# A change to a kernel

A Trainium2 kernel in Tile. Each change is traced through the code before it is run; then its result is given, and at the end why.

## The inputs

From the reference program:

~~~python
kernel_name = 'mk_adaln_d2_jaxref_r8_4f40ed'
~~~

The reference program's inputs, by name, type and shape:

~~~text
L0_attn_x: float32 [16, 512, 128]
L0_attn_w_attn: float32 [128, 384]
L0_attn_w_proj: float32 [128, 128]
L0_ffn_W_r: float32 [128, 128]
L0_ffn_W_k: float32 [128, 128]
L0_ffn_W_v: float32 [128, 128]
L0_ffn_mu_r: float32 [128]
L0_ffn_mu_k: float32 [128]
L0_c: float32 [16, 128]
L0_wmod: float32 [128, 768]
L1_attn_Wq: float32 [128, 128]
L1_attn_Wk: float32 [128, 128]
L1_attn_Wv: float32 [128, 128]
L1_attn_Wg: float32 [128, 128]
L1_attn_Wo: float32 [128, 128]
L1_attn_gn_w: float32 [128]
L1_attn_gn_b: float32 [128]
L1_ffn_Wqkv: float32 [384, 128]
L1_ffn_bqkv: float32 [384]
L1_ffn_Wo: float32 [128, 128]
L1_ffn_bo: float32 [128]
L1_ffn_g1: float32 [128]
L1_ffn_be1: float32 [128]
L1_ffn_g2: float32 [128]
L1_ffn_be2: float32 [128]
L1_ffn_Wg: float32 [8, 128]
L1_ffn_W1: float32 [8, 128, 512]
L1_ffn_b1: float32 [8, 512]
L1_ffn_W2: float32 [8, 512, 128]
L1_ffn_b2: float32 [8, 128]
L1_c: float32 [16, 128]
L1_wmod: float32 [128, 768]
~~~

## The kernel

This version passes the check below. Parts that the changes do not touch are left out, as marked.

~~~python
import math
from contextlib import ExitStack
from itertools import repeat
import numpy as np
import concourse.bass as bass
import concourse.tile as tile
from concourse import mybir
from concourse._compat import with_exitstack
from concourse.masks import make_identity
F32 = mybir.dt.float32
BF16 = mybir.dt.bfloat16
U32, I32 = mybir.dt.uint32, mybir.dt.int32
AF = mybir.ActivationFunctionType
ALU = mybir.AluOpType
AX = mybir.AxisListType
P = 128
B, T, C = 16, 512, 128
NH, HD = 16, 8
MH, MD = 4, 32
NE, DF = 8, 512
NFC = DF // P
NBLK = 16
CH = 32
NCH = T // CH
NG = T // P
NC = P // CH
HV = HD + 1
RG, RH = 4, 4
GRP = 8
DUO = 2 * B
WIDTH = 5
SPACE, SPACE2 = 10.0, 4.0
NX = WIDTH + 1
LATE = 12
LANDING = 4.5
RATE, DELAY = 230.0, 2.2
EARLY = 9
NTILE, NW, NIN, NHID = 7, 5, 6, 3
NBANK = 8
NVAL, NATT = 3, 2
ND = P // DUO
LN_EPS = 1e-5
DEN_EPS = 1e-6
NEG = -1e30
TS = 2 * P
REGION = B * T + TS
SPARE = NE * REGION
ROUTED = [2] * (NBLK // 2 - 1) + [1, 1]
PICKS = [0, 1] + [4] * (NBLK // 2 - 3) + [2, 0]
MOST, MOST_G = max(PICKS), 4 * max(ROUTED)
NPAIR = B * T // TS - sum(PICKS)
NROW = 7
NSLOT = NPAIR + NE - 1
NPART = NPAIR * 2
R_RES, R_X, R_LOG, R_G, R_ID, R_END = np.cumsum([0, C, C, NE, C, 1]).tolist()
E_W1, E_W2, E_B1, E_B2, E_END = np.cumsum([0, DF, DF, NFC, 1]).tolist()
NONE = 1 << 20
V_MUR, V_MUK, V_GNW, V_GNB, V_BQ, V_BK, V_BV, V_BO, V_G1, V_BE1, V_G2, V_BE2 = range(12)
NVEC = 12
NMOD = 7
NGATE = NMOD - 1
# ... lines 62 to 70 left out
) = np.cumsum(
    [
        0, P, RH * HV, RH, CH, NE, P, P, 4 * NBLK, NSLOT, NPART, NE, MOST * NE, MOST * NE, MOST * NE,
        3, 1, 2 * T, 2 * T,
    ]
).tolist()
def constants():
    f32 = np.float32
    c = np.zeros((P, K_END), f32)
    r = np.arange(P)
    c[:, K_BLK : K_BLK + P] = r[:, None] // HD == r[None, :] // HD
    c[:, K_OWN : K_OWN + RH * HV] = r[:, None] % RH == np.arange(RH * HV)[None, :] // HV
    c[:, K_HEAD : K_HEAD + RH] = r[:, None] % RH == np.arange(RH)[None, :]
    c[:, K_CAUSAL : K_CAUSAL + CH] = r[:, None] % CH <= np.arange(CH)[None, :]
    c[:, K_RANK : K_RANK + NE] = NE - np.arange(NE, dtype=f32)
    same = r[:, None] % DUO // B == r[None, :] % DUO // B
    c[:, K_MASK : K_MASK + P] = np.where(same, f32(0.0), f32(NEG))
    time = np.arange(T).reshape(NC, NG, CH).transpose(1, 0, 2).ravel()
    inv_freq = f32(1.0) / f32(10000.0) ** (np.arange(0, HD, 2, dtype=f32) / f32(HD))
    freqs = inv_freq[r % (RH * HD) // RH % (HD // 2)][:, None] * time.astype(f32)[None, :]
    head = r // (RH * HD) * RH + r % RH
    gamma = 1.0 - 2.0 ** (-5.0 - head.astype(np.float64))
    decay = gamma[:, None] ** (time.astype(np.float64) - T // 2)[None, :]
    for a, by in enumerate((decay * HD**-0.5, 1.0 / decay)):
        c[:, K_COS + a * T : K_COS + (a + 1) * T] = np.cos(freqs) * by
        c[:, K_SIN + a * T : K_SIN + (a + 1) * T] = np.sin(freqs) * by
# ... lines 97 to 111 left out
class Chain:
    def __init__(self, steps, ready, rank, of=None):
        self.steps, self.ready, self.rank, self.of = steps, ready, rank, of
        self.next, self.parts, self.ended = "", 0, False
    def start(self, until):
        at = self.ready
        if self.next:
            at = max(at, until.get(self.next[0], 0.0))
        return at, self.next.endswith("-"), self.rank, self.ready
def queued(chains, apart, width, rank=lambda n: n, now=[0.0], side=(), behind=0):
    chains, whole, begin, free = iter(chains), [], 0.0, 0.0
    running = [Chain(steps, 0.0, -1) for steps in side]
# ... lines 124 to 163 left out
def tile_adaln(ctx: ExitStack, tc: tile.TileContext, x, wa, wb, vec, wex, const, out):
    nc = tc.nc
    mm = nc.tensor.matmul
    tt, ts = nc.vector.tensor_tensor, nc.vector.tensor_scalar
    stt = nc.vector.scalar_tensor_tensor
    cp = ctx.enter_context(tc.tile_pool(name="const", bufs=1))
    dp = ctx.enter_context(tc.tile_pool(name="dram", bufs=1, space=bass.MemoryType.DRAM))
    token_rows = dp.tile([B * T, R_LOG], F32, name="token_rows")
    sorted_rows = dp.tile([SPARE + TS, R_END], F32, name="sorted_rows")
    mod_rows = dp.tile([B, NMOD * C], F32, name="mod_rows")
    blocks = ExitStack()
    ap = blocks.enter_context(tc.tile_pool(name="causal", bufs=1))
    wa_sb = ap.tile([P, A_END - A_ATTN], F32, name="wa_sb")
    wa_mod = ap.tile([P, A_ATTN], F32, name="wa_mod")
    trig = ap.tile([P, K_END - K_COS], F32, name="trig")
    vec_sb = cp.tile([P, NVEC], F32, name="vec_sb")
    con = cp.tile([P, K_COS], F32, name="con")
    wb_mod = ap.tile([P, B_Q], F32, name="wb_mod")
    wb_sb = cp.tile([P, B_END - B_Q], F32, name="wb_sb")
    wk = blocks.enter_context(tc.tile_pool(name="work", bufs=1))
    rp = blocks.enter_context(tc.tile_pool(name="rec", bufs=1))
    p1 = blocks.enter_context(tc.tile_pool(name="ps1", bufs=1, space=bass.MemoryType.PSUM))
    def bank_at(n):
        return p1.tile([P, T], F32, tag=f"bank{n}", name="bank")
    def own(b, shape, tag, bufs=1):
        return wk.tile(shape, F32, tag=f"{tag}{b % WIDTH}", name=tag, bufs=bufs)
    def of_set(a, shape, tag):
        return wk.tile(shape, F32, tag=f"{tag}_{a}", name=tag, bufs=1)
    def work(tag, b, bufs=1):
        return own(b, [P, T], tag, bufs)
    free_values, free_sets, now = [], [], [0.0]
    free_banks = list(range(NBANK))
    def taken(free):
        yield ""
        while not free:
            yield "D0.5"
        return free.pop(0)
    held = {}
    def banks(n):
        yield ""
        while len(free_banks) < n:
            yield "D0.5"
        got = []
        for _ in range(n):
            at = free_banks.pop(0)
            t = bank_at(at)
            held[id(t)] = (at, t)
            got.append(t)
        return got
    def bank():
        (t,) = yield from banks(1)
        return t
    def back(*tiles):
        for t in tiles:
            free_banks.append(held.pop(id(t))[0])
    X, here, done = {}, {}, set()
    def loaded(b):
        X[b] = wk.tile([P, NG, C], F32, tag=f"x{b % NX}", name="x", bufs=1)
        nc.sync.dma_start(out=X[b], in_=x[b].rearrange("(g p) c -> p g c", p=P))
    def after(flag):
        yield ""
        while flag not in done:
            yield "D0.5"
    def landed_at(what):
        yield ""
        while what not in here:
            yield "D0.5"
        yield "D%.1f" % max(0.0, here[what] - now[0])
    order = ExitStack()
# ... lines 233 to 247 left out
    def wa_col(at, n=C):
        return wa_sb[:, at - A_ATTN : at - A_ATTN + n]
    def wb_col(at, n=C):
        return wb_sb[:, at - B_Q : at - B_Q + n]
    def wcol(sb, at, n=C):
        return sb[:, at : at + n]
    def v(i):
        return vec_sb[:, i : i + 1]
    def groups(t):
        return t.rearrange("p (g m) -> p g m", m=P)
    blk = wcol(con, K_BLK)
    own_head = wcol(con, K_OWN, RH * HV)
    causal = wcol(con, K_CAUSAL, CH)
    mask = wcol(con, K_MASK)
    mu = vec_sb[:, V_MUR : V_MUK + 1]
    ident = cp.tile([P, P], F32, name="ident")
    lneps = cp.tile([P, 1], F32, name="lneps")
    eps4 = cp.tile([P, NG], F32, name="eps4")
    power = cp.tile([P, NG], F32, name="power")
    avg = cp.tile([P, P], F32, name="avg")
    cen = cp.tile([P, P], F32, name="cen")
    keep = rp.tile([P, RH * HV, NCH], F32, name="keep")
    omu = cp.tile([P, 2], F32, name="omu")
    gain = cp.tile([P, C], F32, name="gain")
    wvt = cp.tile([P, C], F32, name="wvt")
    wv1 = cp.tile([P, C], F32, name="wv1")
    cen_h = cp.tile([P, P], F32, name="cen_h")
    wrot = ap.tile([P, 2, P], F32, name="wrot")
    wend = ap.tile([P, 3, C], F32, name="wend")
    v_heads, v_chunks, states, values, v_rows = [], [], [], [], []
    for n in range(NVAL):
        v_heads.append(rp.tile([P, NCH, RH, RG * HV], F32, name=f"v_heads{n}"))
        v_chunks.append(rp.tile([P, NG, 2, NH * HV], F32, name=f"v_chunks{n}"))
        values.append(rp.tile([P, NG, NH, HV], F32, name=f"values{n}"))
        v_rows.append(dp.tile([CH, NCH, NH * HV], F32, name=f"v_rows{n}"))
    for n in range(NATT):
        states.append(rp.tile([P, RG, RH * HV, NCH], F32, name=f"states{n}"))
    def blanks():
        yield "G1.4"
        make_identity(nc, ident)
        nc.gpsimd.memset(lneps, LN_EPS)
        nc.gpsimd.memset(eps4, LN_EPS)
        nc.gpsimd.memset(power, -0.5)
        yield "G1.8"
        for t in values:
            nc.gpsimd.memset(t, 1.0)
        done.add("values")
        yield "G0.8"
        nc.gpsimd.memset(keep, 1.0)
        nc.gpsimd.memset(keep[:, :, 0:1], 0.0)
        for n in range(NATT):
            yield "G2.0"
            nc.gpsimd.memset(states[n], 0.0)
            free_sets.append(n)
        yield "G0.2"
        nc.gpsimd.memset(avg, 1.0 / C)
    def blank_values():
        for n in range(NVAL):
            yield "V1.1"
            nc.vector.memset(v_chunks[n], 0.0)
            yield "V2.1"
            nc.vector.memset(v_heads[n], 0.0)
            yield from after("values")
            free_values.append(n)
    mods = [cp.tile([P, 6, B], F32, name=f"mod{n}") for n in range(2)]
    mod0, mod1 = mods
    def modulation(n, sb, lands):
        yield "D%.1f" % lands
        yield "A0.3"
        ct = sb[:, 0:B]
        sg = cp.tile([P, B], F32, name=f"mod{n}_sg")
# ... lines 319 to 323 left out
        for i in range(6):
            mm(
                ps[:, i * B : (i + 1) * B],
                lhsT=sb[:, B + i * C : B + (i + 1) * C],
# ... lines 328 to 335 left out
        for i in (1, 4):
            ts(m[:, i, :], m[:, i, :], 1.0, None, ALU.add)
        done.add(f"mod{n}")
        yield "V0.8"
        for i in (2, 5):
            g = m[:, i, :]
            sign = cp.tile([P, B], F32, name=f"mod{n}_s{i}")
            ts(sign, g, 0.0, 2.0, ALU.is_ge, ALU.mult)
            ts(sign, sign, -1.0, None, ALU.add)
            size = cp.tile([P, B], F32, name=f"mod{n}_a{i}")
            stt(size, g, -1.0, g, ALU.mult, ALU.max)
            stt(g, size, 0.25, sign, ALU.max, ALU.mult)
    def gates():
        yield [modulation(0, wa_mod, 4.5), modulation(1, wb_mod, 9.0)]
        yield "V0.6"
        ts(omu, mu, -1.0, 1.0, ALU.mult, ALU.add)
        gbe2 = cp.tile([P, B], F32, name="gbe2")
        ts(gbe2, mod1[:, 5, :], v(V_BE2), None, ALU.mult)
        gg2 = cp.tile([P, B], F32, name="gg2")
        ts(gg2, mod1[:, 5, :], v(V_G2), None, ALU.mult)
        shift = cp.tile([P, B], F32, name="shift")
        ts(shift, mod1[:, 3, :], v(V_BO), None, ALU.add)
        of_entry = (mod0[:, 2], mod0[:, 5], mod1[:, 2], gbe2, mod1[:, 4], shift, gg2)
        got = yield from banks(2)
        yield "P1.6"
        for n, m in enumerate(of_entry):
            nc.tensor.transpose(got[n // 4][0:B, n % 4 * C : (n % 4 + 1) * C], m, ident)
        yield "V1.2"
        mod_sb = of_set(NATT - 1, [P, RG, T], "sc").rearrange("p r t -> p (r t)")[0:B, 0 : NMOD * C]
        for n, ps in enumerate(got):
            at = slice(4 * n * C, min(NMOD, 4 * n + 4) * C)
            nc.vector.tensor_copy(mod_sb[:, at], ps[0:B, 0 : at.stop - at.start])
        back(*got)
        yield "S0.5"
        nc.sync.dma_start(out=mod_rows, in_=mod_sb)
        here["rows"] = now[0] + 2.5
        done.add("omu")
        yield "D20.0"
        for n in range(GRP):
            yield "S0.5"
            nc.sync.dma_start(out=gain[n * B : (n + 1) * B], in_=mod_rows[:, NGATE * C :])
    def end_weights():
        yield "D10.5"
        yield "V0.6"
        nc.vector.tensor_copy(wend[:, 0], wa_col(A_PROJ))
        ts(wend[:, 1], wa_col(A_V), 0.5, None, ALU.mult)
        ts(wend[:, 2], wb_mod[:, B_O : B_O + C], 0.5, None, ALU.mult)
        done.add("wend")
    def turned_weights():
        yield "D20.0"
        yield "V0.9"
        tt(cen, ident, avg, ALU.subtract)
        wrot_v = wrot.rearrange("p a (r d) -> p (a r) d", d=RH * HD)
        wqk = wb_col(B_Q, 2 * C).rearrange("p (n d) -> p n d", d=RH * HD)
        half = RH * HD // 2
        ts(wrot_v[:, :, 0:half], wqk[:, :, half:], -1.0, None, ALU.mult)
        nc.vector.tensor_copy(wrot_v[:, :, half:], wqk[:, :, 0:half])
        ts(cen_h, blk, -1.0 / HD, None, ALU.mult)
        tt(cen_h, cen_h, ident, ALU.add)
        ps = yield from bank()
        yield "P0.4"
        nc.tensor.transpose(ps[:, 0:C], wb_col(B_V), ident)
        yield "V0.3"
        nc.vector.tensor_copy(wvt, ps[:, 0:C])
        yield "P0.5"
        mm(ps[:, C : 2 * C], lhsT=wvt, rhs=cen_h, start=True, stop=True)
        yield "V0.3"
        nc.vector.tensor_copy(wv1, ps[:, C : 2 * C])
        back(ps)
        done.add("turned")
    def apart(group, inst):
        tc.declare_no_dep(inst, group=group, reason="rows of different tokens")
        tc.add_to_no_dep_group(group, inst)
# ... lines 409 to 430 left out
    def turned(xn, b, m, i, dst, parts):
        ps = yield from bank()
        yield "P0.9"
        for g in range(NG):
            nc.tensor.transpose(parts(ps)[:, g], xn[:, g, :], ident)
        yield "A0.8"
        nc.scalar.activation(
            dst, ps, AF.Identity, bias=m[:, i, b : b + 1], scale=m[:, i + 1, b : b + 1]
        )
        back(ps)
    def norm(b, m, i, dst, parts):
        xn = groups(work("q", b))
        yield from normed(b, xn)
        yield from after("mod0" if m is mod0 else "mod1")
        yield from turned(xn, b, m, i, dst, parts)
    by_time = token_rows.rearrange("(g p s) k -> s p g k", s=B, p=P)
    def closing_weights(b, w):
        yield from landed_at("rows")
        yield "S0.6"
        nc.sync.dma_start(
            out=w.rearrange("p n c -> p (n c)"),
            in_=mod_rows[b : b + 1, 0 : NGATE * C].to_broadcast([P, NGATE * C]),
        )
        yield "D4.0"
        yield from after("wend")
        yield "G1.0"
        nc.gpsimd.tensor_tensor(w[:, 0:3], w[:, 0:3], wend, ALU.mult)
        done.add(("w", b))
    def spread(t):
        return t.rearrange("p (g c s) -> p c g s", g=NG, c=NC)
    def at_chunk(ch):
        return ch % NG * NC + ch // NG
    def by_token(ps, src, w):
        for g in range(NG):
            mm(
                groups(ps)[:, g, :],
                lhsT=groups(src)[:, g, :],
                rhs=w,
                start=True,
                stop=True,
            )
    def spread_values(b, h, wv, a):
        vt = values[a]
        here.pop(("chunks", a), None)
        here.pop(("heads", a), None)
        v_ps = yield from bank()
        yield "P1.0"
        by_token(v_ps, h, wv)
        yield "A0.6"
        nc.scalar.copy(
            vt.rearrange("p g n k -> p (g n) k")[:, :, 0:HD],
            v_ps.rearrange("p (n d) -> p n d", d=HD),
        )
        back(v_ps)
        yield Begun([handed_out(a)])
    def handed_out(a):
        vt, vh, vc, vr = values[a], v_heads[a], v_chunks[a], v_rows[a]
        rows = vt.rearrange("p g n k -> p g (n k)")
        yield "S0.6"
        nc.sync.dma_start(
            out=vr.rearrange("s (c g) k -> c s (g k)", c=NC), in_=rows.rearrange("p g k -> p (g k)")
        )
        lands = now[0] + 3.6
        yield "S2.6"
        for c in range(NC):
            at = slice(c * CH, (c + 1) * CH)
            nc.sync.dma_start(out=vc[at, :, c % 2], in_=rows[at])
        here["chunks", a] = now[0] + 5.0
        yield "D%.1f" % max(0.0, lands - now[0] - 2.6)
        yield "S2.6"
        for n in range(RH):
            nc.sync.dma_start(
                out=vh[n * CH : (n + 1) * CH, :, n],
                in_=vr[:, :, n * RG * HV : (n + 1) * RG * HV],
            )
        here["heads", a] = now[0] + 5.0
    def masked(a, k):
        t = of_set(a, [P, NCH, RH, CH], "kh")
        for n in range(RH):
            nc.scalar.activation(
                t[:, :, n, :],
                k.rearrange("p (n s) -> p n s", s=CH),
                AF.Copy,
                scale=con[:, K_HEAD + n : K_HEAD + n + 1],
            )
        return t
    def attended(b, own_values, q, k):
        vh, vc = v_heads[own_values], v_chunks[own_values]
        own_set = yield from taken(free_sets)
        state, o_ps = states[own_set], []
        sc = of_set(own_set, [P, RG, T], "sc")
        def states_before():
            kt_ps = yield from bank()
            yield "P0.7"
            for g in range(NG):
                nc.tensor.transpose(groups(kt_ps)[:, g, :], groups(k)[:, g, :], ident)
            yield "V0.7"
            kt = work("h", b)
            nc.vector.tensor_copy(kt, kt_ps)
            back(kt_ps)
            yield from landed_at(("chunks", own_values))
            d_ps = yield from banks(2)
            for g in range(NG):
                yield "P0.35"
                for r in range(RG):
                    for n in range(2):
                        rows = slice(n * 64, (n + 1) * 64)
                        mm(
                            d_ps[n][r * 32 : (r + 1) * 32, 0 : 2 * NG * RH * HV].rearrange(
                                "p (c g j) -> p c g j", c=2, g=NG
                            )[:, :, g],
                            lhsT=groups(kt)[rows, g, r * 32 : (r + 1) * 32],
                            rhs=vc[rows, g].rearrange("p c (m k) -> p (c m) k", m=RH)[
                                :, :, r * HV : (r + 1) * HV
                            ],
                            start=True,
                            stop=True,
                        )
            added = of_set(own_set, [P, RH * HV, NCH], "added")
            for n in range(2):
                yield "V0.65"
                tt(
                    added.rearrange("p j c -> p c j")[:, n * NCH // 2 : (n + 1) * NCH // 2, :],
                    d_ps[n][:, 0 : 2 * NG * RH * HV].rearrange("p (c j) -> p c j", j=RH * HV),
                    own_head.unsqueeze(1).to_broadcast([P, NCH // 2, RH * HV]),
                    ALU.mult,
                )
            back(*d_ps)
            yield "V1.35"
            nc.vector.tensor_tensor_scan(
                added.rearrange("p j n -> p (j n)"),
                keep.rearrange("p j n -> p (j n)"),
                added.rearrange("p j n -> p (j n)"),
                0.0,
                ALU.mult,
                ALU.add,
            )
            yield [copied(n, added) for n in range(2)]
        def copied(n, sums):
            yield "G1.5" if n else "A1.4"
            for r in range(n, RG, 2):
                rows = slice(r * 32, (r + 1) * 32)
                copy = nc.gpsimd.tensor_copy if n else nc.scalar.copy
                copy(state[rows, r], sums[rows])
        def within_chunks():
            yield "A2.7"
            kh = masked(own_set, k)
            by_block = q.rearrange("p (n s) -> p n s", s=CH)
            past = []
            def causal_only(rr, st_ps):
                yield "V1.3"
                for r, t in enumerate(st_ps):
                    tt(
                        sc[:, 2 * rr + r].rearrange("p (n t) -> p n t", t=CH),
                        t.rearrange("p (n t) -> p n t", t=CH),
                        causal.unsqueeze(1).to_broadcast([P, NCH, CH]),
                        ALU.mult,
                    )
                back(*st_ps)
                yield ""
                past.append(rr)
            for rr in range(2):
                s_ps = yield from banks(2)
                yield "P1.4"
                for n in range(NG):
                    for c in range(NC):
                        for r in range(2):
                            rows = slice((2 * rr + r) * 32, (2 * rr + r + 1) * 32)
                            at = at_chunk(n * NC + c)
                            mm(
                                groups(s_ps[r])[c * CH : (c + 1) * CH, n],
                                lhsT=by_block[rows, at],
                                rhs=kh[rows, at].rearrange("p m s -> p (m s)"),
                                start=True,
                                stop=True,
                            )
                yield "A1.2"
                for r in range(2):
                    nc.scalar.copy(sc[:, 2 * rr + r], s_ps[r])
                back(*s_ps)
                st_ps = yield from banks(2)
                yield "P1.25"
                for r in range(2):
                    for n in range(NG):
                        nc.tensor.transpose(
                            groups(st_ps[r])[:, n], groups(sc[:, 2 * rr + r])[:, n], ident
                        )
                yield Begun([causal_only(rr, st_ps)])
            yield ""
            while not past:
                yield "D0.1"
            yield from landed_at(("heads", own_values))
            o_ps.extend((yield from banks(2)))
            for r in range(RG):
                while len(past) <= r // 2:
                    yield "D0.1"
                yield "P0.45"
                for n in range(2):
                    for c, a in turns:
                        g = 2 * a + n
                        k0 = (n * RG + r) * RH * HV
                        mm(
                            o_ps[a][c * CH : (c + 1) * CH, k0 : k0 + RH * HV],
                            lhsT=groups(sc[:, r])[:, g, c * CH : (c + 1) * CH],
                            rhs=vh[:, g * NC + c, :, r * HV : (r + 1) * HV],
                            start=n == 0 and r == 0,
                            stop=False,
                            skip_group_check=True,
                        )
        turns = [(c, (c + d) % 2) for d in range(2) for c in range(NC)]
        yield [states_before(), within_chunks()]
        for n in range(2):
            yield "P1.2"
            for c, a in turns:
                ch = (2 * a + n) * NC + c
                if ch:
                    mm(
                        o_ps[a][c * CH : (c + 1) * CH, n * NH * HV : (n + 1) * NH * HV],
                        lhsT=q.rearrange("p (n s) -> p n s", s=CH)[:, at_chunk(ch)],
                        rhs=state[:, :, :, ch - 1].rearrange("p r j -> p (r j)"),
                        start=False,
                        stop=n == 1,
                        skip_group_check=True,
                    )
        free_values.append(own_values)
        free_sets.append(own_set)
        return o_ps, [o[:, 0 : 2 * NH * HV].rearrange("p (n k) -> p n k", k=HV) for o in o_ps]
    def closed(b, y, w, finish):
        y_ps = yield from bank()
        yield "P0.7"
        for g in range(NG):
            nc.tensor.transpose(groups(y_ps)[:, g, :], groups(y)[:, g, :], ident)
        yt = work("h", b)
        yield from finish(yt, y_ps)
        yield from after(("w", b))
        pr = yield from bank()
        yield "P1.1"
        by_token(pr, yt, w)
        yield "V0.8"
        xb = X[b].rearrange("p g c -> p (g c)")
        tt(xb, xb, pr, ALU.add)
        back(pr)
    def next_entry(b):
        yield "S0.6"
        loaded(b)
        here["x", b] = now[0] + 4.5
    def linear_attention(b):
        w = own(b, [P, NGATE, C], "gated")
        yield Begun([closing_weights(b, w)] + [next_entry(b + 1)] * (WIDTH <= b < B - 1))
        yield from landed_at(("x", b))
        h = work("h", b)
        yield from norm(b, mod0, 0, h, spread)
        own_values = yield from taken(free_values)
        qk = [work(tag, b) for tag in "qk"]
        def queries_and_keys():
            qk_ps = yield from banks(2)
            yield "P1.9"
            for a in range(2):
                mm(qk_ps[a], lhsT=wa_col(A_ATTN + a * C), rhs=h, start=True, stop=True)
            yield [positive(a, qk_ps[a]) for a in range(2)]
        def positive(a, ps):
            yield "A1.3"
            t = qk[a]
            nc.scalar.activation(t, ps, AF.Relu, scale=-1.0)
            nc.scalar.activation(t, t, AF.Exp, scale=-1.0)
            yield "V0.7"
            stt(t, ps, 0.0, t, ALU.max, ALU.add)
            back(ps)
        yield [
            queries_and_keys(),
            spread_values(b, h, wa_col(A_ATTN + 2 * C), own_values),
        ]
        o_ps, halves = yield from attended(b, own_values, *qk)
        y = work("q", b)
        for a, o in enumerate(halves):
            yield "V1.0"
            rd = own(b, [P, 2 * NH], "rd", bufs=2)
            ts(rd, o[:, :, HD], DEN_EPS, None, ALU.add)
            nc.vector.reciprocal(rd, rd)
            tt(
                y[:, a * 2 * C : (a + 1) * 2 * C].rearrange("p (n d) -> p n d", d=HD),
                o[:, :, 0:HD],
                rd.unsqueeze(2).to_broadcast([P, 2 * NH, HD]),
                ALU.mult,
            )
            back(o_ps[a])
        def finish(yt, y_ps):
            yield "A0.6"
            nc.scalar.copy(yt, y_ps)
            back(y_ps)
        yield from closed(b, y, w[:, 0], finish)
        return w
    def channel_mix(b, w):
        hs = work("h", b)
        yield from norm(b, mod0, 3, hs, groups)
        yield "G1.1"
        late = work("th", b)
        nc.scalar.mul(late[:, 0:1], hs[:, 0:1], -1.0)
        nc.gpsimd.tensor_tensor(late[:, 1:T], hs[:, 0 : T - 1], hs[:, 1:T], ALU.subtract)
        xk, xr = work("k", b), work("q", b)
        yield from after("omu")
        for n, t in ((1, xk), (0, xr)):
# ... lines 733 to 735 left out
        yield "P2.0"
        mm(k_ps, lhsT=wa_col(A_K), rhs=xk, start=True, stop=True)
        by_token(r_ps, xr, wa_col(A_R))
        yield "A1.9"
        th = work("th", b)
        nc.scalar.activation(th, r_ps, AF.Tanh, scale=0.5)
        ka = work("h", b)
        nc.scalar.activation(ka, k_ps, AF.Relu)
        nc.scalar.activation(ka, ka, AF.Square)
        back(r_ps, k_ps)
        vp = yield from bank()
        yield "P1.1"
        by_token(vp, ka, w[:, 1])
        yield "V0.8"
        stt(th, th, 1.0, vp, ALU.add, ALU.mult)
        back(vp)
        yield "G1.3"
        xb = X[b].rearrange("p g c -> p (g c)")
        nc.gpsimd.tensor_tensor(xb, xb, th, ALU.add)
    def retention(b, w):
        yield from after("turned")
        h = work("h", b)
        yield from norm(b, mod1, 0, h, spread)
        own_values = yield from taken(free_values)
        qk = {}
        def summed(a, t, rot):
            yield "G1.3"
            nc.gpsimd.tensor_tensor(t, t, rot, ALU.add)
            qk[a] = t
        def queries_and_keys():
            for a in range(2):
                ps, rot_ps = yield from banks(2)
                yield "P1.9"
                mm(ps, lhsT=wb_col(B_Q + a * C), rhs=h, start=True, stop=True)
                mm(rot_ps, lhsT=wrot[:, a, :], rhs=h, start=True, stop=True)
                yield ""
                while len(qk) < a:
                    yield "D0.1"
                yield "V1.4"
                t, rot = work("qk"[a], b), work("th", b)
                tt(t, ps, wcol(trig, a * T, T), ALU.mult)
                tt(rot, rot_ps, wcol(trig, K_SIN - K_COS + a * T, T), ALU.mult)
                back(ps, rot_ps)
                yield Begun([summed(a, t, rot)]) if a == 0 else [summed(a, t, rot)]
        yield [queries_and_keys(), spread_values(b, h, wv1, own_values)]
        g_ps = yield from bank()
        yield "P1.0"
        mm(
            g_ps.rearrange("p (c g s) -> p c g s", c=NC, g=NG),
            lhsT=wb_col(B_G),
            rhs=spread(h),
            start=True,
            stop=True,
        )
        yield "A0.7"
        gate = work("th", b)
        nc.scalar.activation(gate, g_ps, AF.Tanh, scale=0.5)
        yield "V0.8"
        stt(gate, gate, 1.0, g_ps, ALU.add, ALU.mult)
        back(g_ps)
        o_ps, halves = yield from attended(b, own_values, qk[0], qk[1])
        y = work("q", b)
        def head_norm(a, o):
            yield "A0.4"
            yv = y[:, a * 2 * C : (a + 1) * 2 * C].rearrange("p (n d) -> p n d", d=HD)
            rd = own(b, [P, 2 * NH], "rd", bufs=2)
            nc.scalar.activation(yv, o[:, :, 0:HD], AF.Square)
            yield "V0.4"
            nc.vector.tensor_reduce(rd, yv, AX.X, ALU.add)
            yield "A0.3"
            nc.scalar.activation(rd, rd, AF.Sqrt, bias=lneps, scale=1.0 / HD)
            yield "V0.6"
            nc.vector.reciprocal(rd, rd)
            tt(yv, o[:, :, 0:HD], rd.unsqueeze(2).to_broadcast([P, 2 * NH, HD]), ALU.mult)
            back(o_ps[a])
        yield [head_norm(a, o) for a, o in enumerate(halves)]
        def finish(yt, y_ps):
            yield "A0.8"
            nc.scalar.activation(yt, y_ps, AF.Identity, bias=v(V_GNB), scale=v(V_GNW))
            back(y_ps)
            yield "V0.7"
            tt(yt, yt, gate, ALU.mult)
        yield from closed(b, y, w[:, 2], finish)
    wg = cp.tile([P, NE], F32, name="wg")
    wgc = cp.tile([P, 2, NE], F32, name="wgc")
    tri = cp.tile([P, P], BF16, name="tri")
    ones = cp.tile([P, P], BF16, name="ones")
    CE = C + NE
    w_end = cp.tile([P, 2, CE], F32, name="w_end")
    b_qkv = cp.tile([P, 3], F32, name="b_qkv")
    def router_weights():
        yield "V0.4"
        ts(wg, wb_col(B_GATE, NE), v(V_G1), None, ALU.mult)
        nc.vector.tensor_copy(tri, wcol(con, K_TRI))
        nc.vector.memset(ones, 1.0)
        wg_ps = yield from bank()
        yield "P0.6"
        mm(wg_ps[:, 0:NE], lhsT=cen, rhs=wg, start=True, stop=True)
        mm(
            wg_ps[:, NE : 2 * NE],
            lhsT=v(V_BE1).to_broadcast([P, P]),
            rhs=wb_col(B_GATE, NE),
            start=True,
# ... lines 839 to 847 left out
        wo_ps, bo_ps = yield from banks(2)
        yield "P0.3"
        nc.tensor.transpose(wo_ps[:, 0:C], wb_col(B_O2), ident)
        yield "V0.3"
        nc.vector.tensor_copy(wvt, wo_ps[:, 0:C])
        yield "P1.2"
        mm(wo_ps[:, C:CE], lhsT=wvt, rhs=wgc[:, 0, :], start=True, stop=True)
        for n in range(3):
            mm(
                bo_ps[:, n : n + 1],
                lhsT=wb_col(B_QKV + n * C),
# ... lines 859 to 866 left out
    def blank_rows():
        yield "D60.0"
        blank = con[:, K_NONE + 1 - R_END : K_NONE + 1]
        for e in range(NE + 1):
            yield "S0.7"
            nc.sync.dma_start(
                out=sorted_rows[e * REGION : e * REGION + TS].rearrange("(p a) k -> p a k", a=2),
                in_=blank.unsqueeze(1).to_broadcast([P, 2, R_END]),
            )
            yield "D8.0"
    def both_layers(b):
        w = yield from linear_attention(b)
        yield from channel_mix(b, w)
        yield from retention(b, w)
        yield "G1.3"
        res, xn = work("k", b), groups(work("q", b))
        nc.gpsimd.tensor_tensor(
            groups(res), X[b], w[:, 3].unsqueeze(1).to_broadcast([P, NG, C]), ALU.add
        )
        def residual():
            yield "S0.6"
            nc.sync.dma_start(out=by_time[b, :, :, R_RES:R_X], in_=groups(res))
        def last_norm():
            yield from normed(b, xn)
            for n, op in ((4, ALU.mult), (5, ALU.add)):
                yield "G1.3"
                nc.gpsimd.tensor_tensor(xn, xn, w[:, n : n + 1].to_broadcast([P, NG, C]), op)
            yield "S0.6"
            nc.sync.dma_start(out=by_time[b, :, :, R_X:R_LOG], in_=xn)
        yield [residual(), last_norm()]
        if b == 4:
            yield from router_weights()
    queued(
        (both_layers(b) for b in range(B)),
        repeat(SPACE),
        WIDTH,
        lambda n: min(n, 2 * LATE - n),
        now,
        side=[gates(), blanks(), blank_values(), end_weights(), turned_weights(), blank_rows()],
    )
    order.close()
    blocks.close()
    wk = ctx.enter_context(tc.tile_pool(name="work2", bufs=2))
    tp = ctx.enter_context(tc.tile_pool(name="tiles", bufs=1))
    p1 = ctx.enter_context(tc.tile_pool(name="ps1b", bufs=1, space=bass.MemoryType.PSUM))
    free_banks[:] = range(8)
    free_k, free_att = [0, 1], [0, 1]
    free_tiles, free_w, free_in, free_hid = (list(range(n)) for n in (NTILE, NW, NIN, NHID))
    def work(tag, bufs=2):
        return wk.tile([P, T], F32, tag=tag, name=tag, bufs=bufs)
    def small(shape, tag, dtype=F32, bufs=2):
        return wk.tile(shape, dtype, tag=tag, name=tag, bufs=bufs)
    def table(shape, name, dtype=F32):
        return wk.tile(shape, dtype, name=name, bufs=1)
# ... lines 921 to 932 left out
    for n in range(2):
        t = wk.tile([P, 4 * ND, MH, DUO], F32, name=f"k_own{n}", bufs=1)
        nc.gpsimd.memset(t, 0.0)
        k_own.append(t)
        t = wk.tile([P, 4 * MH, ND, DUO], F32, name=f"att_own{n}", bufs=1)
        nc.vector.memset(t, 0.0)
        att_own.append(t)
    for n in range(NROW):
        t = wk.tile([P, 4, R_END], F32, name=f"rows{n}", bufs=1)
        rows_of.append(t)
    def duos(t):
        return t.rearrange("p (n m) -> p n m", m=DUO)
    def halves(ps):
        return [t[:, 0 : 2 * CE].rearrange("p (g k) -> p g k", k=CE) for t in ps]
    valued = []
    now[0] = 0.0
    busy = [0.0]
    def moved(kb):
        busy[0] = max(busy[0], now[0]) + kb / RATE
        return busy[0] + DELAY
    def wait_until(us):
        return "D%.1f" % max(0.0, us - now[0])
    def attention(i):
        yield ""
        while len(scattered) <= i - NROW:
            yield "D0.5"
        yield wait_until(landed.get(i - NROW, 0.0))
        yield "S0.4"
        row = rows_of[i % NROW]
        nc.sync.dma_start(out=row[:, :, R_RES:R_LOG], in_=by_group[:, 4 * i : 4 * i + 4])
        lands = moved(4 * P * R_LOG / 256)
        if i < NROW:
            yield "G0.9"
            nc.gpsimd.tensor_copy(row[:, :, R_G:R_ID], gain.unsqueeze(1).to_broadcast([P, 4, C]))
        yield ""
        yield wait_until(lands)
# ... lines 969 to 983 left out
        def queries():
            yield "A0.7"
            nc.scalar.activation(q, qk_ps[0], AF.Identity, bias=b_qkv[:, 0:1])
            back(qk_ps[0])
        def keys(odd, step):
            yield step
            for n in range(odd, MH, 2):
                rows = slice(n * MD, (n + 1) * MD)
                src = duos(qk_ps[1])[rows]
                if odd:
                    ts(ko[rows, :, n], src, b_qkv[rows, 1:2], None, ALU.add)
                else:
                    nc.scalar.activation(
                        ko[rows, :, n], src, AF.Identity, bias=b_qkv[rows, 1:2]
                    )
        vt = wk.tile([P, 4, CE], F32, tag="vt", name="vt", bufs=3)
        def values():
            v_ps = yield from banks(2)
            yield "P1.2"
# ... lines 1003 to 1035 left out
        sc = work("sc")
# ... lines 1037 to 1070 left out
        while i not in valued:
# ... lines 1072 to 1086 left out
        nc.scalar.activation(o, ot_ps, AF.Identity, bias=b_qkv[:, 2:3])
# ... lines 1088 to 1136 left out
    def route(k, first, n, eq):
# ... lines 1138 to 1170 left out
        cum = wk.tile([P, NE, ng + 1], F32, tag=f"cum{n}", name="cum", bufs=4)
# ... lines 1172 to 1232 left out
        both = small([P, 2, MOST, MOST * NE], "both")[:, :, 0:npick]
# ... lines 1234 to 1237 left out
        sums = small([P, 2, MOST], "sums")[:, :, 0:npick]
# ... lines 1239 to 1253 left out
        at = next_row[:, 0]
# ... lines 1255 to 1284 left out
        def all_slots(t):
            return t.unsqueeze(1).to_broadcast([P, NSLOT, 2 * NE])
# ... lines 1287 to 1302 left out
        sums = table([P, 3, NSLOT], "slot_sums")
# ... lines 1304 to 1311 left out
        for a, b, n, at in ((0, NPAIR, 2, K_ROW), (NPAIR, NSLOT, 1, K_ROW + 2)):
# ... lines 1313 to 1320 left out
    def expert_tile(picked, at, parts, taken_rows=None):
        n = parts * P
        def part_of(step):
            return step if parts == 2 else step[0] + str(0.6 * float(step[1:]))
# ... lines 1325 to 1327 left out
        row = nc.sync.value_load(picked[0:1, 0, at : at + 1], min_val=0, max_val=SPARE)
        e = nc.sync.value_load(picked[0:1, 1, at : at + 1], min_val=0, max_val=NE - 1)
        w = tp.tile([P, E_END], F32, tag="w", name="w", bufs=NW)
# ... lines 1331 to 1335 left out
        x_in = tp.tile([P, 2, R_END], F32, tag="x_in", name="x_in", bufs=NIN)
# ... lines 1337 to 1349 left out
        y = tp.tile([P, TS], F32, tag="y", name="y", bufs=NTILE)[:, 0:n]
# ... lines 1351 to 1373 left out
        hid += [tp.tile([P, 2 * TS], F32, tag=f"hid{d}", name="hid", bufs=NHID) for d in range(2)]
        yield [half_hidden(d) for d in range(2)]
        o_ps = yield from bank()
# ... lines 1377 to 1395 left out
        st = tp.tile([P, 2, 6], F32, tag="l_st", name="l_st", bufs=NTILE)
        mv = tp.tile([P, 2, 2], F32, tag="l_mv", name="l_mv", bufs=NTILE)
# ... lines 1398 to 1402 left out
        rs = tp.tile([P, 2], F32, tag="l_rs", name="l_rs", bufs=NTILE)[:, 0:parts]
# ... lines 1404 to 1406 left out
        to = tp.tile([P, 2], U32, tag="l_to", name="l_to", bufs=NTILE)[:, 0:parts]
# ... lines 1408 to 1411 left out
        off = tp.tile([P, 2], F32, tag="l_off", name="l_off", bufs=NTILE)[:, 0:parts]
        stt(off, mv[:, 0:parts, 0], -1.0, rs, ALU.mult, ALU.mult)
        yield part_of("A0.95")
        z = tp.tile([P, 2, C], F32, tag="z", name="z", bufs=NTILE)[:, 0:parts]
# ... lines 1416 to 1443 left out
    def last_tiles(upto):
        yield "V9.0"
        picked, taken_rows = slots(upto)
        yield Begun(expert_tile(picked, s, 2 if s < NPAIR else 1, taken_rows) for s in range(NSLOT))
    of_block = [(k, n, sum(ROUTED[:k])) for k, n in enumerate(ROUTED) for _ in range(n)]
    logits = {}
    def attend_and_route(i):
        k, n, first = of_block[i]
        row = yield from attention(i)
        if k not in logits:
            logits[k] = wk.tile([P, MOST_G, NE], F32, tag="logits", name="logits", bufs=4)[:, 0 : 4 * n]
            ready[k] = 0
        at = 4 * (i - first)
        yield from normed_rows(i, row, logits[k][:, at : at + 4])
        ready[k] += 1
        if ready[k] == n:
            yield Begun([route(k, first, n, logits[k])])
    with tc.manual_schedule():
        queued((attend_and_route(i) for i in range(NBLK)), repeat(SPACE2), NROW, now=now, behind=3)
def kernel(**inputs):
# ... lines 1464 to 1466 left out
    def packed(*columns):
        return np.ascontiguousarray(np.concatenate(columns, axis=1))
# ... lines 1469 to 1531 left out
    args = [
        nc.dram_tensor(
# ... lines 1534 to 1537 left out
    args.append(nc.dram_tensor("out_x", (B, T, C), F32, kind="ExternalOutput").ap())
# ... lines 1539 to 1545 left out
~~~

## The check

Each version is built for the chip and then run in the instruction-level simulator with its race detector on. The run must end, and the outputs must be finite and agree with the reference within bounds. A version can fail by a data race, a semaphore race, a deadlock, NaN or inf, wrong values, a read of memory that it has not written, or a refusal by the build. The simulator fills memory that was never written with NaN and refuses most reads of bytes that still belong to an earlier tile. Tile gives a tile its slot at its first write; tiles of one tag take their slots in the order in which the code first writes them, while other ready work may be reordered; a deadlock over slots is found when the kernel is built.

## Change 1, to the kernel above

~~~diff
--- before.py
+++ after.py
@@ -29,9 +29,9 @@
 GRP = 8
 DUO = 2 * B
 WIDTH = 5
-SPACE, SPACE2 = 10.0, 4.0
+SPACE, SPACE2 = 0.0, 4.0
 NX = WIDTH + 1
-LATE = 12
+LATE = 11
 LANDING = 4.5
 RATE, DELAY = 230.0, 2.2
 EARLY = 9
@@ -274,14 +274,12 @@
     cen_h = cp.tile([P, P], F32, name="cen_h")
     wrot = ap.tile([P, 2, P], F32, name="wrot")
     wend = ap.tile([P, 3, C], F32, name="wend")
-    v_heads, v_chunks, states, values, v_rows = [], [], [], [], []
+    v_heads, v_chunks, values, v_rows = [], [], [], []
     for n in range(NVAL):
         v_heads.append(rp.tile([P, NCH, RH, RG * HV], F32, name=f"v_heads{n}"))
         v_chunks.append(rp.tile([P, NG, 2, NH * HV], F32, name=f"v_chunks{n}"))
         values.append(rp.tile([P, NG, NH, HV], F32, name=f"values{n}"))
         v_rows.append(dp.tile([CH, NCH, NH * HV], F32, name=f"v_rows{n}"))
-    for n in range(NATT):
-        states.append(rp.tile([P, RG, RH * HV, NCH], F32, name=f"states{n}"))
     def blanks():
         yield "G1.4"
         make_identity(nc, ident)
@@ -295,10 +293,7 @@
         yield "G0.8"
         nc.gpsimd.memset(keep, 1.0)
         nc.gpsimd.memset(keep[:, :, 0:1], 0.0)
-        for n in range(NATT):
-            yield "G2.0"
-            nc.gpsimd.memset(states[n], 0.0)
-            free_sets.append(n)
+        free_sets.extend(range(NATT))
         yield "G0.2"
         nc.gpsimd.memset(avg, 1.0 / C)
     def blank_values():
@@ -514,10 +509,11 @@
                 scale=con[:, K_HEAD + n : K_HEAD + n + 1],
             )
         return t
-    def attended(b, own_values, q, k):
+    def attended(b, own_values, q, k, seen):
         vh, vc = v_heads[own_values], v_chunks[own_values]
         own_set = yield from taken(free_sets)
-        state, o_ps = states[own_set], []
+        o_ps, past = [], []
+        sums = of_set(own_set, [P, RH * HV, NCH], "sums")
         sc = of_set(own_set, [P, RG, T], "sc")
         def states_before():
             kt_ps = yield from bank()
@@ -546,11 +542,10 @@
                             start=True,
                             stop=True,
                         )
-            added = of_set(own_set, [P, RH * HV, NCH], "added")
             for n in range(2):
                 yield "V0.65"
                 tt(
-                    added.rearrange("p j c -> p c j")[:, n * NCH // 2 : (n + 1) * NCH // 2, :],
+                    sums.rearrange("p j c -> p c j")[:, n * NCH // 2 : (n + 1) * NCH // 2, :],
                     d_ps[n][:, 0 : 2 * NG * RH * HV].rearrange("p (c j) -> p c j", j=RH * HV),
                     own_head.unsqueeze(1).to_broadcast([P, NCH // 2, RH * HV]),
                     ALU.mult,
@@ -558,25 +553,17 @@
             back(*d_ps)
             yield "V1.35"
             nc.vector.tensor_tensor_scan(
-                added.rearrange("p j n -> p (j n)"),
+                sums.rearrange("p j n -> p (j n)"),
                 keep.rearrange("p j n -> p (j n)"),
-                added.rearrange("p j n -> p (j n)"),
+                sums.rearrange("p j n -> p (j n)"),
                 0.0,
                 ALU.mult,
                 ALU.add,
             )
-            yield [copied(n, added) for n in range(2)]
-        def copied(n, sums):
-            yield "G1.5" if n else "A1.4"
-            for r in range(n, RG, 2):
-                rows = slice(r * 32, (r + 1) * 32)
-                copy = nc.gpsimd.tensor_copy if n else nc.scalar.copy
-                copy(state[rows, r], sums[rows])
         def within_chunks():
             yield "A2.7"
             kh = masked(own_set, k)
             by_block = q.rearrange("p (n s) -> p n s", s=CH)
-            past = []
             def causal_only(rr, st_ps):
                 yield "V1.3"
                 for r, t in enumerate(st_ps):
@@ -617,44 +604,69 @@
                         )
                 yield Begun([causal_only(rr, st_ps)])
             yield ""
-            while not past:
+            while 0 not in past:
                 yield "D0.1"
             yield from landed_at(("heads", own_values))
             o_ps.extend((yield from banks(2)))
-            for r in range(RG):
-                while len(past) <= r // 2:
-                    yield "D0.1"
-                yield "P0.45"
-                for n in range(2):
-                    for c, a in turns:
-                        g = 2 * a + n
-                        k0 = (n * RG + r) * RH * HV
-                        mm(
-                            o_ps[a][c * CH : (c + 1) * CH, k0 : k0 + RH * HV],
-                            lhsT=groups(sc[:, r])[:, g, c * CH : (c + 1) * CH],
-                            rhs=vh[:, g * NC + c, :, r * HV : (r + 1) * HV],
-                            start=n == 0 and r == 0,
-                            stop=False,
-                            skip_group_check=True,
-                        )
+            yield "P0.9"
+            products(0)
         turns = [(c, (c + d) % 2) for d in range(2) for c in range(NC)]
-        yield [states_before(), within_chunks()]
-        for n in range(2):
-            yield "P1.2"
-            for c, a in turns:
-                ch = (2 * a + n) * NC + c
-                if ch:
+        def out_of(r, g, c):
+            at = (2 * g + r // 2) * RH * HV
+            return o_ps[r % 2][c * CH : (c + 1) * CH, at : at + RH * HV]
+        def products(rr):
+            for g in range(NG):
+                for c, a in turns:
+                    r = 2 * rr + a
                     mm(
-                        o_ps[a][c * CH : (c + 1) * CH, n * NH * HV : (n + 1) * NH * HV],
-                        lhsT=q.rearrange("p (n s) -> p n s", s=CH)[:, at_chunk(ch)],
-                        rhs=state[:, :, :, ch - 1].rearrange("p r j -> p (r j)"),
-                        start=False,
-                        stop=n == 1,
+                        out_of(r, g, c),
+                        lhsT=groups(sc[:, r])[:, g, c * CH : (c + 1) * CH],
+                        rhs=vh[:, g * NC + c, :, r * HV : (r + 1) * HV],
+                        start=rr == 0 and g == 0,
+                        stop=False,
                         skip_group_check=True,
                     )
+        def states(rr):
+            for ch in range(1, NCH):
+                for r in (2 * rr, 2 * rr + 1):
+                    rows = slice(r * 32, (r + 1) * 32)
+                    mm(
+                        out_of(r, ch // NC, ch % NC),
+                        lhsT=q[rows].rearrange("p (n s) -> p n s", s=CH)[:, at_chunk(ch)],
+                        rhs=sums[rows, :, ch - 1],
+                        start=False,
+                        stop=True,
+                        skip_group_check=True,
+                    )
+        yield [states_before(), within_chunks()]
+        views = [
+            o[:, 0 : 2 * NH * HV].rearrange("p (g a m k) -> p a g m k", a=2, m=RH, k=HV) for o in o_ps
+        ]
+        yield "P0.85"
+        states(0)
+        yield from seen(0, [o[:, 0] for o in views])
+        while 1 not in past:
+            yield "D0.1"
+        yield "P0.9"
+        products(1)
+        yield "P0.85"
+        states(1)
+        yield from seen(1, [o[:, 1] for o in views])
         free_values.append(own_values)
         free_sets.append(own_set)
-        return o_ps, [o[:, 0 : 2 * NH * HV].rearrange("p (n k) -> p n k", k=HV) for o in o_ps]
+        return o_ps
+    def of_bank(y, a):
+        return y.rearrange("p (n a m d) -> p a n m d", a=2, m=RH, d=HD)[:, a]
+    def scaled(y, o_ps, rd):
+        for a, o in enumerate(o_ps):
+            yield "V0.45"
+            tt(
+                of_bank(y, a),
+                o[:, 0 : 2 * NH * HV].rearrange("p (n m k) -> p n m k", m=RH, k=HV)[:, :, :, 0:HD],
+                rd[:, a].rearrange("p g b m -> p (g b) m").unsqueeze(3).to_broadcast([P, 2 * NG, RH, HD]),
+                ALU.mult,
+            )
+            back(o)
     def closed(b, y, w, finish):
         y_ps = yield from bank()
         yield "P0.7"
@@ -700,20 +712,16 @@
             queries_and_keys(),
             spread_values(b, h, wa_col(A_ATTN + 2 * C), own_values),
         ]
-        o_ps, halves = yield from attended(b, own_values, *qk)
+        rd = own(b, [P, 2, NG, 2, RH], "rd")
+        def sums_of_keys(rr, parts):
+            yield "V0.35"
+            for a, o in enumerate(parts):
+                ts(rd[:, a, :, rr], o[:, :, :, HD], DEN_EPS, None, ALU.add)
+        o_ps = yield from attended(b, own_values, *qk, sums_of_keys)
         y = work("q", b)
-        for a, o in enumerate(halves):
-            yield "V1.0"
-            rd = own(b, [P, 2 * NH], "rd", bufs=2)
-            ts(rd, o[:, :, HD], DEN_EPS, None, ALU.add)
-            nc.vector.reciprocal(rd, rd)
-            tt(
-                y[:, a * 2 * C : (a + 1) * 2 * C].rearrange("p (n d) -> p n d", d=HD),
-                o[:, :, 0:HD],
-                rd.unsqueeze(2).to_broadcast([P, 2 * NH, HD]),
-                ALU.mult,
-            )
-            back(o_ps[a])
+        yield "V0.25"
+        nc.vector.reciprocal(rd, rd)
+        yield from scaled(y, o_ps, rd)
         def finish(yt, y_ps):
             yield "A0.6"
             nc.scalar.copy(yt, y_ps)
@@ -793,22 +801,30 @@
         yield "V0.8"
         stt(gate, gate, 1.0, g_ps, ALU.add, ALU.mult)
         back(g_ps)
-        o_ps, halves = yield from attended(b, own_values, qk[0], qk[1])
+        rd = own(b, [P, 2, NG, 2, RH], "rd")
+        y2 = work("k", b)
+        def squares(rr, parts):
+            for a, o in enumerate(parts):
+                yield "A0.3"
+                nc.scalar.activation(
+                    y2.rearrange("p (g b a m d) -> p a b g m d", g=NG, b=2, a=2, d=HD)[:, a, rr],
+                    o[:, :, :, 0:HD],
+                    AF.Square,
+                )
+        o_ps = yield from attended(b, own_values, qk[0], qk[1], squares)
         y = work("q", b)
-        def head_norm(a, o):
-            yield "A0.4"
-            yv = y[:, a * 2 * C : (a + 1) * 2 * C].rearrange("p (n d) -> p n d", d=HD)
-            rd = own(b, [P, 2 * NH], "rd", bufs=2)
-            nc.scalar.activation(yv, o[:, :, 0:HD], AF.Square)
-            yield "V0.4"
-            nc.vector.tensor_reduce(rd, yv, AX.X, ALU.add)
-            yield "A0.3"
-            nc.scalar.activation(rd, rd, AF.Sqrt, bias=lneps, scale=1.0 / HD)
-            yield "V0.6"
-            nc.vector.reciprocal(rd, rd)
-            tt(yv, o[:, :, 0:HD], rd.unsqueeze(2).to_broadcast([P, 2 * NH, HD]), ALU.mult)
-            back(o_ps[a])
-        yield [head_norm(a, o) for a, o in enumerate(halves)]
+        yield "V0.65"
+        nc.vector.tensor_reduce(
+            rd.rearrange("p a g b m -> p g b a m"),
+            y2.rearrange("p (g b a m d) -> p g b a m d", g=NG, b=2, a=2, d=HD),
+            AX.X,
+            ALU.add,
+        )
+        yield "A0.3"
+        nc.scalar.activation(rd, rd, AF.Sqrt, bias=lneps, scale=1.0 / HD)
+        yield "V0.25"
+        nc.vector.reciprocal(rd, rd)
+        yield from scaled(y, o_ps, rd)
         def finish(yt, y_ps):
             yield "A0.8"
             nc.scalar.activation(yt, y_ps, AF.Identity, bias=v(V_GNB), scale=v(V_GNW))
@@ -900,7 +916,7 @@
         (both_layers(b) for b in range(B)),
         repeat(SPACE),
         WIDTH,
-        lambda n: min(n, 2 * LATE - n),
+        lambda n: n if n < LATE else 100 - n,
         now,
         side=[gates(), blanks(), blank_values(), end_weights(), turned_weights(), blank_rows()],
     )
~~~

### Trace

1. Hunks in order.
- `SPACE` 10→0, `LATE` 12→11: emission order of the chains.
- `states` tiles and their memsets go; `free_sets.extend(range(NATT))`.
- `attended` gains `seen`; `past` moves out; tag `added_{a}` becomes `sums_{a}` [128, 36, 16], created at the top.
- `copied` goes; the wait becomes `0 not in past`; `products(0)`.
- New `out_of`, `products`, `states`: `o_ps[r % 2]`, K=32 matmuls on row tile r, `seen` reads between them.
- `of_bank`, `scaled`: y and rd views.
- Linear attention: `rd` [128,2,4,2,4], `sums_of_keys`.
- Retention: `rd`, `y2 = work("k", b)`, `squares`, a five-dim `tensor_reduce`.
- New rank lambda.

2. Layout of `out_of`. RH·HV = 36, so `at = (2g + r//2)·36`. r=0,g=0: bank 0, columns 0–35. r=2,g=1: bank 0, 108–143. r=3,g=3: bank 1, 252–287. The top, 288, equals `2*NH*HV` and fits 512. `views` "(g a m k)" gives g=4 and a=r//2, so `o[:, rr]` is round rr; the list index is the bank, r%2. The y column is g·128 + r·32 + m·8 + d, as before. In `of_bank`, n·64 + a·32 with n = 2g + r//2 equals g·128 + (r//2)·64 + (r%2)·32. `rd[:, a]` "(g b) m" has strides 8, 4, 1 and matches. The indices agree.

3. Written-bits. `turns` = (0,0),(1,1),(2,0),(3,1),(0,1),(1,0),(2,1),(3,0): each quadrant and bank once per g. `start=rr == 0 and g == 0` therefore fires once per bank × quadrant, on the first matmul there. The Trainium skill, "PSUM — Partial Sum Buffer", says that first matmul clears the bits of the bank on its quadrant, and later ones overwrite where clear and add where set. g=1..3 overwrite columns 72, 144, 216. `states(0)` adds: ch=1 → g=0,c=1; ch=15 → g=3,c=3, `sums[rows, :, 14]`. `products(1)` overwrites the cleared columns 36, 108, 180, 252, and `states(1)` adds. `stop=True` leaves bits alone, and the hardware allows a synchronised read of a partial sum. Chunk 0 gets no state, as `if ch:` did before.

4. State matmul. The old rhs held `sums[rows]` in block r and zero elsewhere, so K=128 reduced to the 32 rows of r. The new `lhsT=q[rows]` and `rhs=sums[rows, :, ch - 1]` both start at partition 32r; the output starts at 32c. Same sum, legal tile position (32r, 32c).

5. Do two row tiles write one bank unsynchronised? `states(0)`: r=0 → bank 0, r=1 → bank 1. `states(1)`: r=2 → bank 0, r=3 → bank 1. Within a round each row tile has its own bank. Between row tile 0 and row tile 2 on bank 0 stand the `seen(0)` reads of both banks on another engine. They wait for `states(0)`, and `products(1)` waits for them through Tile's same-bank serialisation of two engines. What stays open is `products(rr)` (K=128, all rows) followed directly by `states(rr)` on one bank. The collision the skill describes is between row tiles of one tiling mode; here the rows overlap, and matmuls start and end in program order. This is a small residual risk.

6. `past`: `causal_only` appends rr after emitting its `tt`. `products(0)` reads `sc[:,0:2]` after `0 in past`; `products(1)` reads `sc[:,2:4]` after `1 in past`. Both are written first.

7. Tag `rd`, bufs 2→1 in both places, so one slot per `b % WIDTH`. The linear `rd` is finished by `scaled` before retention's `tensor_reduce` first writes the next. All 64 elements are written: 2 rounds × 2 banks × 16. Clean.

8. Tag `k{b%5}`, bufs=1. `work("qk"[a], b)` with a=1 gives retention's key tile; `y2` takes the same slot at its first write, `squares(0)`. The readers of k in `attended` are the `kt_ps` transposes and `masked`, both emitted inside `yield [states_before(), within_chunks()]`, before `seen(0)`. Neither depends on `y2`, so the release comes first and no cycle forms. `res = work("k", b)` follows the reduce, the last reader of `y2`. Tag `q`: `y` is first written in `scaled`, after `states(1)`, the last reader of q.

9. Operand of the reduce. The y2 input strides: g 128, b 64, a 32, m 8, d 1, counts 4,2,2,4,8. That is five free dims as written, but fully contiguous, 512 elements. The output `rd` "p g b a m" has strides 8, 4, 32, 1: four free dims; (g b) merges to 8×4, leaving three. The Trainium skill, "SBUF — State Buffer", says an operand is a start address with step/count pairs in a 4-D layout. Five unmerged free dims exceed that; merged they fit. Whether the builder merges them for a reduce over `AX.X` the Trainium skill does not say. The order (g,b,a,m) matches on both sides, so values are right if it builds. This is the chief open risk. `squares` has output strides 128, 8, 1 (three dims) and one PSUM input; `scaled` has three free dims on each operand, one PSUM input. The `Sqrt` on `rd` is contiguous.

10. The removed memsets. No `states` reader remains. They delayed `free_sets`; sets are now free earlier. `keep` is emitted just before the `extend`, so the scan finds it written. Set 1's tag `sc_1` is also used by `gates` for `mod_sb`. Could a chain write `sc_1` around it? `mod_sb` is written in one step and read by one DMA a step later. A chain reaches `attended` only after `after("mod0")`, the norm, and the q/k steps; `sc` is first written after `masked` and the score matmuls. `modulation(1)` lands at 9.0. If an `sc_1` tile were written first, `mod_sb` would wait for its release, which needs `products(1)`. That does not depend on `mod_rows`, though `gates` holds two banks and in-order vector work could be caught. The second chain must pass about 10 µs of steps after 4.5, later than `gates` at about 12. The removed memsets ended near 8, so their removal moves little.

11. `SPACE = 0` starts five chains at once. `ident` is emitted in the first `blanks` step; `avg` now comes earlier; `values`, `omu`, `wend`, `turned` have flags. `queued`, `normed` and the initial loads are left out. Banks: a chain holds its two `o_ps` while waiting on `1 in past`, and `causal_only(1)` already holds its `st_ps` and needs none. At most two sets are in `attended`. The X tags: b+1 is loaded into `x{(b+1)%6}`, last used by b−5, whose chain order with the rank for n ≥ 11 (89, 88, …, 85) rests on `queued`. Space shrinks by two 9,216-byte tiles per partition.

12. Weighing. No printed line gives a certain fault: indices, written-bits, row-tile banks and slot order all close. Possible faults, ranked: a build refusal of the five-dim reduce, a conflict at the `products`/`states` boundary, a slot deadlock from the new spacing. The riskiest new access is row tiles r and r+2 writing one `o_ps` bank, closed by `yield from seen(0, [o[:, 0] for o in views])`. The forecast is a pass.

Verdict before the run: it passes the check (chance of passing: 62 in 100).

### Result

The version passed the check.

## Why change 1 passed

A near version failed with a data race:

~~~text
PsumBankConflict: PSUM bank conflict (core 0): PE WRITE(bank_623) and the earlier PE WRITE(bank_623) both use PSUM bank 4, partitions 32-63, and nothing orders them: the earlier instruction is PE instruction #276 and engine PE is only synchronized with PE instructions through #199. PSUM collision: two Tensor Engine matmuls from different row tiles (stationary operands at SBUF partitions 0 and 64, tiling mode 32x32) write the same PSUM bank quadrant (partitions 32-63 and 32-63) without ordering. The PE array runs different row tiles of one tiling mode concurrently; on trn2 this is NRT error 1004 (PSUM_COLLISION) at 4 or more fp32 columns per matmul and silently wrong sums at 1-2 columns.
[cut]
~~~

From that version to this one (the hunks that bear on the fault; 2 others are left out):

~~~diff
--- before.py
+++ after.py
@@ -510,8 +510,8 @@
             )
         return t
-    def attended(b, own_values, q, k):
+    def attended(b, own_values, q, k, seen):
         vh, vc = v_heads[own_values], v_chunks[own_values]
         own_set = yield from taken(free_sets)
-        o_ps = []
+        o_ps, past = [], []
         sums = of_set(own_set, [P, RH * HV, NCH], "sums")
         sc = of_set(own_set, [P, RG, T], "sc")
@@ -636,23 +636,36 @@
                         rhs=sums[rows, :, ch - 1],
                         start=False,
-                        stop=rr == 1,
+                        stop=True,
                         skip_group_check=True,
                     )
-        past = []
         yield [states_before(), within_chunks()]
+        views = [
+            o[:, 0 : 2 * NH * HV].rearrange("p (g a m k) -> p a g m k", a=2, m=RH, k=HV) for o in o_ps
+        ]
         yield "P0.85"
         states(0)
+        yield from seen(0, [o[:, 0] for o in views])
         while 1 not in past:
             yield "D0.1"
-        yield "P1.75"
+        yield "P0.9"
         products(1)
+        yield "P0.85"
         states(1)
+        yield from seen(1, [o[:, 1] for o in views])
         free_values.append(own_values)
         free_sets.append(own_set)
-        return o_ps, [
-            o[:, 0 : 2 * NH * HV].rearrange("p (n m k) -> p n m k", m=RH, k=HV) for o in o_ps
-        ]
-    def of_half(y, a):
+        return o_ps
+    def of_bank(y, a):
         return y.rearrange("p (n a m d) -> p a n m d", a=2, m=RH, d=HD)[:, a]
+    def scaled(y, o_ps, rd):
+        for a, o in enumerate(o_ps):
+            yield "V0.45"
+            tt(
+                of_bank(y, a),
+                o[:, 0 : 2 * NH * HV].rearrange("p (n m k) -> p n m k", m=RH, k=HV)[:, :, :, 0:HD],
+                rd[:, a].rearrange("p g b m -> p (g b) m").unsqueeze(3).to_broadcast([P, 2 * NG, RH, HD]),
+                ALU.mult,
+            )
+            back(o)
     def closed(b, y, w, finish):
         y_ps = yield from bank()
@@ -700,18 +713,14 @@
             spread_values(b, h, wa_col(A_ATTN + 2 * C), own_values),
         ]
-        o_ps, halves = yield from attended(b, own_values, *qk)
+        rd = own(b, [P, 2, NG, 2, RH], "rd")
+        def sums_of_keys(rr, parts):
+            yield "V0.35"
+            for a, o in enumerate(parts):
+                ts(rd[:, a, :, rr], o[:, :, :, HD], DEN_EPS, None, ALU.add)
+        o_ps = yield from attended(b, own_values, *qk, sums_of_keys)
         y = work("q", b)
-        for a, o in enumerate(halves):
-            yield "V1.0"
-            rd = own(b, [P, 2 * NH // RH, RH], "rd", bufs=2)
-            ts(rd, o[:, :, :, HD], DEN_EPS, None, ALU.add)
-            nc.vector.reciprocal(rd, rd)
-            tt(
-                of_half(y, a),
-                o[:, :, :, 0:HD],
-                rd.unsqueeze(3).to_broadcast([P, 2 * NH // RH, RH, HD]),
-                ALU.mult,
-            )
-            back(o_ps[a])
+        yield "V0.25"
+        nc.vector.reciprocal(rd, rd)
+        yield from scaled(y, o_ps, rd)
         def finish(yt, y_ps):
             yield "A0.6"
@@ -793,25 +802,28 @@
         stt(gate, gate, 1.0, g_ps, ALU.add, ALU.mult)
         back(g_ps)
-        o_ps, halves = yield from attended(b, own_values, qk[0], qk[1])
+        rd = own(b, [P, 2, NG, 2, RH], "rd")
+        y2 = work("k", b)
+        def squares(rr, parts):
+            for a, o in enumerate(parts):
+                yield "A0.3"
+                nc.scalar.activation(
+                    y2.rearrange("p (g b a m d) -> p a b g m d", g=NG, b=2, a=2, d=HD)[:, a, rr],
+                    o[:, :, :, 0:HD],
+                    AF.Square,
+                )
+        o_ps = yield from attended(b, own_values, qk[0], qk[1], squares)
         y = work("q", b)
-        def head_norm(a, o):
-            yield "A0.4"
-            yv = of_half(y, a)
-            rd = own(b, [P, 2 * NH // RH, RH], "rd", bufs=2)
-            nc.scalar.activation(yv, o[:, :, :, 0:HD], AF.Square)
-            yield "V0.4"
-            nc.vector.tensor_reduce(rd, yv, AX.X, ALU.add)
-            yield "A0.3"
-            nc.scalar.activation(rd, rd, AF.Sqrt, bias=lneps, scale=1.0 / HD)
-            yield "V0.6"
-            nc.vector.reciprocal(rd, rd)
-            tt(
-                yv,
-                o[:, :, :, 0:HD],
-                rd.unsqueeze(3).to_broadcast([P, 2 * NH // RH, RH, HD]),
-                ALU.mult,
-            )
-            back(o_ps[a])
-        yield [head_norm(a, o) for a, o in enumerate(halves)]
+        yield "V0.65"
+        nc.vector.tensor_reduce(
+            rd.rearrange("p a g b m -> p g b a m"),
+            y2.rearrange("p (g b a m d) -> p g b a m d", g=NG, b=2, a=2, d=HD),
+            AX.X,
+            ALU.add,
+        )
+        yield "A0.3"
+        nc.scalar.activation(rd, rd, AF.Sqrt, bias=lneps, scale=1.0 / HD)
+        yield "V0.25"
+        nc.vector.reciprocal(rd, rd)
+        yield from scaled(y, o_ps, rd)
         def finish(yt, y_ps):
             yield "A0.8"
~~~

The weak place is `states(rr)`. Its matmuls take `lhsT=q[rows]`, 32 rows from partition 32r, and write `o_ps[r % 2]`. So row tile 0 in `states(0)` and row tile 2 in `states(1)` both write `o_ps[0]`.

The message states the deciding rule, and the Trainium skill, "PSUM — Partial Sum Buffer", agrees: writes from different row tiles of one tiling mode into one bank × quadrant collide unless software orders them. Each write here has 36 columns, above the 4 at which error 1004 appears.

The near version issued `states(0)`, `products(1)` and `states(1)` with only queue order between them. The message's stationary partitions 0 and 64 are r=0 and r=2. Partitions 32-63 are `ch % NC == 1`, first reached at ch=1. The pair is likely `states(0)` against `states(1)`.

This version adds `yield from seen(0, [o[:, 0] for o in views])`. `sums_of_keys` on VectorE, or `squares` on ScalarE, reads both banks on all 128 partitions and waits for `states(0)` to complete. Tile keeps two engines apart on one bank, so `products(1)` waits for that read, and `states(1)` queues behind it.

The change to `stop=True` likely plays no part. Removing `seen(0)` alone: not run. A run on the chip: not run.

The trace in hindsight. Step 5 decided it: it found row tiles 0 and 2 sharing bank 0 and named the `seen(0)` reads as the ordering. Step 12 quoted the closing line.



The pass settles three doubts for the build and the simulator: the five-dim `tensor_reduce` of step 9 builds, the `products`/`states` boundary of step 5 raises no conflict, and the spacing of steps 10 and 11 gives no slot deadlock.

Step 10 rested on guessed times ("about 10 µs", "about 12") from the partly left-out `modulation` and the left-out `normed`. Step 11's "starts five chains at once" and its X-tag order rested on `queued`, of which only the first lines are printed.

To carry over. When a change cuts a K=128 matmul into 32-row slices, list for each PSUM bank which row tiles of one tiling mode write it, and find a completion wait or an explicit drain between every two of them on one quadrant. Queue order on TensorE, even with other matmuls in between, is not that wait.
